# A change to a kernel

A Trainium2 kernel in raw Bass. Each change is traced through the code before it is run; then its result is given, and at the end why.

## The inputs

From the reference program:

~~~python
kernel_name = 'mk_macaron_d1_jaxref_r4_9d4e77'
~~~

The reference program's inputs, by name, type and shape:

~~~text
L0_attn_x: float32 [8, 512, 256]
L0_attn_weight: float32 [4096, 256]
L0_ffn_wqkv: float32 [2, 256, 1536]
L0_ffn_q_scale: float32 [2, 64]
L0_ffn_k_scale: float32 [2, 64]
L0_ffn_wo: float32 [2, 512, 256]
L0_ffn_ln_g: float32 [2, 256]
L0_ffn_ln_b: float32 [2, 256]
L0_ffn_w1: float32 [2, 256, 1364]
L0_ffn_b1: float32 [2, 1364]
L0_ffn_w2: float32 [2, 682, 256]
L0_ffn_b2: float32 [2, 256]
~~~

## The kernel

This version passes the check below. Parts that the changes do not touch are left out, as marked.

~~~python
from contextlib import ExitStack
import numpy as np
import concourse.bass as bass
from concourse import mybir
ALU = mybir.AluOpType
ACT = mybir.ActivationFunctionType
AX = mybir.AxisListType
F32 = mybir.dt.float32
F32R = mybir.dt.float32r
P = 128
B, N, D = 8, 512, 256
NT = N // P
KD = D // P
HEADS, DH = 8, 64
PAIRS = HEADS // 2
INNER = HEADS * DH
HID = int(D * 4 * 2 / 3)
FJ = HID // P
HR = HID - FJ * P
QK_SCALE = 8.0
EPS = 1e-5
LAYERS = 2
ROUNDS = LAYERS * B
GH = 16
# ... lines 25 to 35 stand in the diff
    inv_freq = (f(1.0) / f(10000.0) ** (half / f(DH))).astype(f)
    t = np.arange(N, dtype=f)
    freqs = t[:, None] * inv_freq[None, :]
    freqs = np.concatenate([freqs, freqs], axis=-1)
    base = (half + f(0.4 * DH)) / f(1.4 * DH)
# ... lines 41 to 50 left out
def build(nc, ctx, x, g_w, wqkv, q_scale, k_scale, wo, ln_g, ln_b, w1, b1, w2, b2, tables, out):
    def sb(name, shape, dt=F32, c=ctx):
        return c.enter_context(nc.sbuf_tensor(name, shape, dt))
    def sem(name):
        return ctx.enter_context(nc.semaphore(name))
    def need(eng, s, value):
        if isinstance(value, int) and value <= 0:
            return
        eng.wait_ge(s, value)
    def need_apart(eng, *waits):
        for s, v in waits:
            need(eng, s, v)
            eng.sem_inc(S["apart"], 1)
# ... lines 64 to 66 left out
    x_mid = nc.dram_tensor("x_mid", (2, B, N, D), F32, kind="Internal").ap()
# ... lines 68 to 74 left out
    rope = sb("rope", [P, 4, NT, DH])
    qks = sb("qks", [P, 2, DH])
    lnp = sb("lnp", [P, 2, KD])
    b1t = sb("b1t", [P, 2 * (FJ + 1)])
    wqkv_s = [sb(f"wqkv_{s}", [P, KD, 3 * INNER], F32R) for s in ("hi", "lo")]
    wo_s = [sb(f"wo_{s}", [P, PAIRS, D], F32R) for s in ("hi", "lo")]
    w1_s = [sb(f"w1_{s}", [P, KD, 2 * HID], F32R) for s in ("hi", "lo")]
# ... lines 82 to 84 left out
    m2 = [[flat[:, w, r * N:(r + 1) * N] for r in range(2)] for w in range(2)]
    sq = [flat[:, 2, 0:N], flat[:, 2, N:2 * N]]
    raw = flat.rearrange("p a b -> p (a b)")
    ffn_mem = ExitStack()
# ... lines 89 to 100 left out
    nT = [sb(f"nT_{s}", [P, KD, N], F32R, ffn_mem) for s in ("hi", "lo")]
    turned_qk = sb("turned_qk", [P, 2, 2, INNER], c=ffn_mem)
    m1 = [[turned_qk[:, w, r, :] for r in range(2)] for w in range(2)]
    qT = sb("qT", [P, PAIRS, N], c=ffn_mem)
    kT = sb("kT", [P, PAIRS, N], c=ffn_mem)
# ... lines 106 to 108 left out
    gate = sb("gate", [P, 2, N], c=ffn_mem)
# ... lines 110 to 112 left out
    rinv = sb("rinv", [P, NT, 2 * HEADS], c=ffn_mem)
    rq = sb("rq", [P, 2, NT, HEADS], c=ffn_mem)
    mx = sb("mx", [P, HEADS, NT], c=ffn_mem)
    nb = sb("nb", [P, HEADS, NT], c=ffn_mem)
    zs = sb("zs", [P, HEADS, NT], c=ffn_mem)
    rz = sb("rz", [P, HEADS, NT], c=ffn_mem)
    st = sb("st", [P, NT, 2, 6], c=ffn_mem)
# ... lines 120 to 125 stand in the diff
    gx = [sb(f"gx{r}", [P, NT, D], c=glb_mem) for r in range(2)]
    flat_w1, flat_w2 = [[w_[:].rearrange("p k d -> p (k d)") for w_ in ws] for ws in (w1_s, w2_s)]
    gy0 = [sb(f"gy_{s}", [P, NT, D], F32R, glb_mem)[:] for s in ("hi", "lo")]
    gy = [gy0, [w_[:, 0:NT * D].rearrange("p (t d) -> p t d", d=D) for w_ in flat_w2]]
    goT = [[w_[:, r * KD * N:(r + 1) * KD * N].rearrange("p (c n) -> p c n", n=N) for w_ in flat_w1]
# ... lines 131 to 138 left out
    gmv = sb("gmv", [P, NT, 2], c=glb_mem)
    gve = sb("gve", [P, NT], c=glb_mem)
# ... lines 141 to 146 stand in the diff
    TB = [psum[:, 2, :], psum[:, 3, :]]
    AV = psum[:, 4, :]
    UB = psum[:, 5, :]
    ACC = [psum[:, 6, :], psum[:, 7, :]]
    names = """apart consts x0_in x0_stats x0_var x0_rs x0_z stage
        w_in0 w_in1 w_hi w_lo w_small rope_ok bias_mm bias_ok
# ... lines 153 to 161 stand in the diff
    def stage_end(eng, k):
# ... lines 163 to 186 stand in the diff
        return stage * (W_A + W_F) + (G_CHUNKS if stage >= 2 else 0)
    G_BASE = 2 * (W_A + W_F)
    CHUNK_DMAS = [1, 1, 1, 1, 1, 3] * 2 + [1] * G_CHUNKS + [1, 1, 1, 1, 1, 3] * 2
    def chunk_in(eng, k):
        eng.wait_ge(S[f"w_in{k % 2}"], 16 * sum(CHUNK_DMAS[k % 2:k + 1:2]))
    def weights_done(eng, k):
        eng.wait_ge(S["w_lo"], k)
# ... lines 194 to 215 left out
    def _(sp):
# ... lines 217 to 221 left out
        sp.wait_ge(S["x0_in"], 16 * 2 * B)
        stage_end(sp, 0)
        def chunk(k, dst_src):
            if k >= 2:
                sp.wait_ge(S["w_lo"], k - 1)
            for dst, src in dst_src:
                sp.dma_start(dst, src).then_inc(S[f"w_in{k % 2}"], 16)
# ... lines 229 to 235 stand in the diff
                sp.dma_start(qks[:, i, :], ap[l:l + 1, :].to_broadcast([P, DH])).then_inc(S["w_small"], 16)
            for kt in range(KD):
                chunk(k + kt, [(WBUF[(k + kt) % 2], wqkv[l, kt * P:(kt + 1) * P, :])])
            chunk(k + 2, [(WBUF[(k + 2) % 2][:, 0:PAIRS * D].rearrange("p (k d) -> p k d", d=D),
                           wo[l].rearrange("(k p) d -> p k d", p=P))])
# ... lines 241 to 247 stand in the diff
            b1v = b1t[:].rearrange("p (j c) -> p c j", c=2)
            for c in range(2):
                lo = HID * (1 - c)
                sp.dma_start(b1v[:, c, 0:FJ], b1[l, lo:lo + FJ * P].rearrange("(j p) -> p j", p=P)
# ... lines 252 to 260 left out
        def prep(n, stored):
            waits = [(S["pe_z"], KD * n), (S["act_x"], n)]
            if stored is not None:
                waits.append((S["x_stored"], stored))
            need_apart(sp, *waits)
            sp.dma_start(xnext[:], tokens(stream, n)).then_inc(S["x_in"], 16)
        def f_part(m, final):
            sp.wait_ge(S["dve_wo"], 2 * m + 2)
            need(sp, S["pe_n"], KD * m)
            need(sp, S["dve_w2"], 2 * m)
            sp.dma_start(nrm[1:P, :, P:D], xmid[0:P - 1, :, P:D]).then_inc(S["shift_in"], 16)
            sp.dma_start(nrm[0:1, 1:NT, P:D], xmid[P - 1:P, 0:NT - 1, P:D]).then_inc(S["shift_in"], 16)
            return final
        def f_tail(m, final, call):
            if final:
                need_apart(sp, (S["pe_n"], KD * (m + 1)))
                before = x if call == 0 else x_mid[1]
                sp.dma_start(nrm[:], tokens(before, m - call * ROUNDS - B)).then_inc(S["xold_in"], 16)
            need_apart(sp, (S["dve_w2"], 2 * m + 2))
            if final:
                after = x_mid[0] if call == 0 else out
                sp.dma_start(tokens(after, m - call * ROUNDS - B), xmid[:]).then_inc(S["x_stored"], 16)
# ... lines 283 to 289 stand in the diff
                    prep(n + 1, {"first": None, "loop0": 16 * (n - 1), "loop1": 16 * (n - 6)}[nxt])
                if f is not None:
                    f_tail(f, final, call)
            def last_f(m, call=call):
                f_part(m, True)
# ... lines 295 to 304 stand in the diff
                    sp.dma_start(gx[b][:], tokens(x_mid[0], b)).then_inc(S["g_in"], 16)
                def store(b, r):
# ... lines 307 to 309 left out
                    sp.dma_start(tokens(stream, b + ROUNDS), gout[:]).then_inc(S["g_out"], 16)
# ... lines 311 to 318 left out
                sp.wait_ge(S["g_sum"], 16 * B)
                sp.wait_ge(S["g_out"], 16 * B + 1)
                stage_end(sp, 2)
    @block.gpsimd
    def _(pool):
# ... lines 324 to 338 left out
        def prep(n, stored):
            pass
        def w_a(stage):
# ... lines 342 to 368 stand in the diff
                    hr, s = (hid[:, i % 2, :], P) if i < FJ else (hid_r[0:HR + 1, :], HR + 1)
# ... lines 370 to 376 stand in the diff
                for i in range(NT):
                    a = P if i == 0 else 0
                    last = nc.gpsimd.tensor_scalar(probs[:, h % 3, i, a:], probs[:, h % 3, i, a:], rz[:, h, i:i + 1],
                                                   1.0, ALU.mult, ALU.mult)
                last.then_inc(S["pool_n"], 1)
        for call in range(2):
# ... lines 383 to 389 stand in the diff
                    nc.gpsimd.tensor_tensor(grs[:], gve[:], minus_half[:, 0:NT], ALU.pow).then_inc(S[s_out], 1)
                def sequence(b, r, which):
# ... lines 392 to 407 left out
    def _(act):
# ... lines 409 to 418 left out
        def w_a(stage):
# ... lines 420 to 426 left out
        def w_f(stage):
# ... lines 428 to 436 left out
        def prep(n, stored):
            need(act, S["pe_qkv"], 12 * n)
            for half in range(KD):
                act.wait_ge(S["pe_z"], KD * n + half + 1)
                if half == 0:
# ... lines 442 to 453 stand in the diff
                    if kind in "qk":
                        w = "qk".index(kind)
                        act.wait_ge(S["dve_rope"], 2 * (NT * n + i) + w + 1)
                        if i == 0:
                            need(act, S["pe_p"], 2 * HEADS * n)
                        else:
                            act.wait_ge(S["dve_sum"], 2 * (NT * n + i) - 1 + w)
                        nc.scalar.activation(sq[w], RB[(3 * i + w) % 2], ACT.Square).then_inc(S["act_sq"], 1)
                    if kind == "v":
                        act.wait_ge(S["pe_qkv"], 12 * n + 3 * i + 3)
                        need(act, S["pe_av"], HEADS * n)
                        copy(v_s[0][:, i].rearrange("p a (s d) -> p a s d", s=3)[:, :, ::2, :],
                             RB[(3 * i + 2) % 2].rearrange("p (a s d) -> p a s d", a=PAIRS, s=2)).then_inc(S["act_v"], 1)
                    if kind in "QK":
# ... lines 468 to 470 left out
                        copy((qT, kT)[w][:, :, i * P:(i + 1) * P],
                             TB[(2 * i + w) % 2].rearrange("p (a q) -> p a q", a=PAIRS)).then_inc(S["act_qk"], 1)
                if m is not None:
                    if kind == "n":
                        need(act, S["pe_w1"], 12 * m)
                        for half in range(KD):
                            act.wait_ge(S["pe_n"], KD * m + half + 1)
                            copy(nT[0][:, half, :], TB[half]).then_inc(S["act_n"], 1)
                    if kind == "g":
# ... lines 480 to 483 left out
                        nc.scalar.activation(gate[0:s, i % 2, :], UB[0:s, :], ACT.Gelu,
                                             bias=b1t[0:s, 2 * i:2 * i + 1]).then_inc(S["act_gate"], 1)
                    if kind == "u":
                        hr, s = (hid[:, i % 2, :], P) if i < FJ else (hid_r[0:HR + 1, :], HR + 1)
                        act.wait_ge(S["dve_hid"], (FJ + 1) * m + i + 1)
                        if i < 2:
                            act.wait_ge(S["pe_av"], HEADS * (m + 1))
# ... lines 491 to 497 stand in the diff
                    h = s - 2
                    for half in range(2):
                        act.wait_ge(S["pe_p"], 2 * (HEADS * n + h) + half + 1)
                        if half == 0 and h >= 2:
                            act.wait_ge(S["pe_av"], HEADS * n + h - 1)
                        elif half == 0 and f is not None:
                            act.wait_ge(S["pe_w2"], (FJ + 1) * (f + 1))
                        w = 4 * P if half == 0 else 3 * P
                        copy(pT[0][:, h % 2, half * 4 * P:half * 4 * P + w], TB[half][:, 0:w]).then_inc(S["act_p"], 1)
                if s in AV_OUT:
                    p = AV_OUT.index(s)
                    act.wait_ge(S["pe_av"], HEADS * n + 2 * p + 2)
                    if p >= 2:
                        act.wait_ge(S["pe_wo"], PAIRS * n + p - 1)
                    copy(oT[0][:, p % 2, :], AV).then_inc(S["act_av"], 1)
                if s < HEADS:
                    act.wait_ge(S["dve_nb"], HEADS * n + s + 1)
                    if s == 0:
                        act.wait_ge(S["dve_rq"], n + 1)
                    for i in range(NT):
                        a = P if i == 0 else 0
                        last = nc.scalar.activation(probs[:, s % 3, i, a:], probs[:, s % 3, i, a:], ACT.Exp,
                                                    bias=nb[:, s, i:i + 1], scale=rq[:, 0, i, s:s + 1],
                                                    accum_out=zs[:, s, i:i + 1])
# ... lines 522 to 537 stand in the diff
                    need(act, S["g_o"], KD * G_STEPS * (b - 1))
                    copy(gy[r][0].rearrange("p t d -> p (t d)"), gn[:].rearrange("p t d -> p (t d)")
# ... lines 540 to 574 left out
    def _(dve):
        V = nc.vector
        for b in range(B):
            dve.wait_ge(S["x0_in"], 16 * B)
            for t in range(b * NT, (b + 1) * NT):
                V.bn_stats(st0[:, t, :], x_all[:, t, :]).then_inc(S["x0_stats"], 1)
        dve.wait_ge(S["x0_stats"], B * NT)
        for t in range(B * NT):
            V.bn_aggr(mv0[:, t, :], st0[:, t, :]).then_inc(S["x0_stats"], 1)
        dve.wait_ge(S["x0_stats"], 2 * B * NT)
        V.tensor_scalar(ve0[:], mv0[:, :, 1], EPS, None, ALU.add).then_inc(S["x0_var"], 1)
# ... lines 586 to 590 left out
        def split_lo(k, outs):
            dve.wait_ge(S["w_hi"], k + 1)
            for lo, hi, i, scale in outs:
                if scale is None:
                    last = V.tensor_tensor(lo, i, f32(hi), ALU.subtract)
                else:
                    last = V.scalar_tensor_tensor(lo, i, scale, f32(hi), ALU.mult, ALU.subtract)
            last.then_inc(S["w_lo"], 1)
        def w_a(stage):
# ... lines 600 to 619 left out
        def w_f(stage):
# ... lines 621 to 632 left out
        def prep(n, stored):
            for half in range(KD):
                dve.wait_ge(S["act_z"], KD * n + half + 1)
# ... lines 636 to 643 stand in the diff
                        w = "qk".index(kind)
                        dve.wait_ge(S["pe_qkv"], 12 * n + 3 * i + w + 1)
                        if i < 2:
                            need(dve, S["pe_p"], 2 * HEADS * n)
# ... lines 648 to 655 left out
                        V.tensor_tensor(m2[w][i % 2].rearrange(h232, h=HEADS, s=2), src.rearrange(h232, h=HEADS, s=2)[:, :, ::-1, :],
                                        sin.unsqueeze(1).to_broadcast([P, HEADS, 2, DH // 2]), ALU.mult
                                        ).then_inc(S["dve_rope"], 1)
                    if kind == "v":
                        dve.wait_ge(S["act_v"], NT * n + i + 1)
# ... lines 661 to 666 stand in the diff
                                            sq[w].rearrange("p (h d) -> p h d", h=HEADS), AX.X, ALU.add
# ... lines 668 to 675 stand in the diff
                        for t in range(NT):
# ... lines 677 to 679 left out
                        for t in range(NT):
                            last = V.bn_stats(st[:, t, 1, :], nrm[:, t, P:D])
# ... lines 682 to 684 left out
                            last = V.bn_aggr(mv[:, t, :], st[:, t])
# ... lines 686 to 692 stand in the diff
                                            ALU.subtract, ALU.mult)
                            last = V.tensor_scalar(nrm[:, t, P:D], nrm[:, t, P:D], mv[:, t, 0:1], rs[:, t:t + 1],
                                                   ALU.subtract, ALU.mult)
                        last.then_inc(S["dve_n"], 1)
                    if kind == "n":
                        for half in range(KD):
                            dve.wait_ge(S["act_n"], KD * m + half + 1)
                            V.tensor_tensor(nT[1][:, half, :], TB[half], f32(nT[0][:, half, :]), ALU.subtract
                                            ).then_inc(S["dve_nlo"], 1)
                    if kind == "a":
                        hr, s = (hid[:, i % 2, :], P) if i < FJ else (hid_r[0:HR, :], HR)
# ... lines 704 to 712 stand in the diff
                            ins = V.tensor_tensor(xv, ACC[b], xv, ALU.add)
                            ins.then_inc(S["dve_add" if final else "dve_w2"], 1)
                            if final:
                                continue
                        if final:
                            dve.wait_ge(S["xold_in"], 16 * finals(m))
                            dve.wait_ge(S["dve_add"], 2 * finals(m))
                            for b in range(2):
# ... lines 721 to 727 stand in the diff
            V.tensor_scalar(rq[:, 0], rinv[:, :, 0:HEADS], QK_SCALE, None, ALU.mult)
            V.tensor_scalar(rq[:, 1], rinv[:, :, 0:HEADS], -QK_SCALE, None, ALU.mult).then_inc(S["dve_rq"], 1)
            for s in range(-1, SLOTS):
                if 0 <= s - 1 < HEADS:
                    h = s - 1
                    dve.wait_ge(S["act_exp"], HEADS * n + h + 1)
                    V.reciprocal(rz[:, h, :], zs[:, h, :]).then_inc(S["dve_rz"], 1)
                if 0 <= s - 2 < HEADS:
                    h = s - 2
                    for half in range(2):
                        dve.wait_ge(S["act_p"], 2 * (HEADS * n + h) + half + 1)
                        a, w = half * 4 * P, (4 - half) * P
                        V.tensor_tensor(pT[1][:, h % 2, a:a + w], TB[half][:, 0:w], f32(pT[0][:, h % 2, a:a + w]),
                                        ALU.subtract).then_inc(S["dve_p"], 1)
                if s in AV_OUT:
                    p = AV_OUT.index(s)
                    dve.wait_ge(S["act_av"], PAIRS * n + p + 1)
                    V.tensor_tensor(oT[1][:, p % 2, :], AV, f32(oT[0][:, p % 2, :]), ALU.subtract
                                    ).then_inc(S["dve_av"], 1)
                if s + 1 < HEADS:
                    h = s + 1
                    for half in range(2):
                        waits = [(S["pe_s"], 2 * (HEADS * n + h) + half + 1)]
                        if half == 0 and h == 0:
                            waits.append((S["pe_qk_t"], 2 * NT * (n + 1)))
                        if half == 0 and h >= 3:
                            waits.append((S["pe_p"], 2 * (HEADS * n + h - 2)))
                        need_apart(dve, *waits)
                        for i in (2 * half, 2 * half + 1):
                            a = P if i == 0 else 0
                            last = V.tensor_tensor_reduce(probs[:, h % 3, i, a:],
                                                          RB[half][:, (i % 2) * 2 * P + a:(i % 2 + 1) * 2 * P],
                                                          mask[:, a:], 1.0, -3e38, ALU.add, ALU.max, mx[:, h, i:i + 1])
                        last.then_inc(S["dve_s"], 1)
                    dve.wait_ge(S["dve_s"], 2 * (HEADS * n + h) + 2)
                    if h == 0:
                        dve.wait_ge(S["dve_rq"], n + 1)
# ... lines 765 to 770 stand in the diff
                dve.wait_ge(S["x_stored"], 16 * n)
            for b in range(2):
                V.tensor_tensor(xmid[:, 2 * b:2 * b + 2, :].rearrange("p t d -> p (t d)"), ACC[b],
                                xin[:, 2 * b:2 * b + 2, :].rearrange("p t d -> p (t d)"), ALU.add
                                ).then_inc(S["dve_wo"], 1)
        for call in range(2):
            def finals(m, call=call):
                return m + 1 - B * (call + 1)
# ... lines 779 to 790 stand in the diff
                        last = V.bn_stats(gst[:, t, :], src[:, t, :])
# ... lines 792 to 796 left out
                def variance(b, s_mv, s_var):
                    dve.wait_ge(S[s_mv], b + 1)
                    V.tensor_scalar(gve[:], gmv[:, :, 1], EPS, None, ALU.add).then_inc(S[s_var], 1)
# ... lines 800 to 879 left out
    def _(pe):
        mm, turn = nc.tensor.matmul, nc.tensor.transpose
        stage_end(pe, 0)
        def three(out_, lhs, rhs, start, stop, **kw):
            mm(out_, lhs[0], rhs[0], start=start, stop=False, **kw)
            mm(out_, lhs[1], rhs[0], start=False, stop=False, **kw)
            return mm(out_, lhs[0], rhs[1], start=False, stop=stop, **kw)
        def w_a(stage):
            weights_done(pe, w_base(stage) + W_A)
        def w_f(stage):
# ... lines 890 to 894 left out
            for j in range(FJ + 1):
                s = P if j < FJ else HR
                for c in range(2):
                    lo = HID * (1 - c) + j * P
# ... lines 899 to 904 left out
        def prep(n, stored):
            pe.wait_ge(S["x_in"], 16 * (n + 1))
            for half in range(KD):
                if stored == "inside":
                    pe.wait_ge(S["dve_p"], 2 * (HEADS * n - 1) + half + 1)
# ... lines 910 to 917 stand in the diff
                        w = "qkv".index(kind)
                        k = 3 * i + w
                        if k == 0:
                            pe.wait_ge(S["dve_z"], KD * (n + 1))
                        if k < 2:
                            need(pe, S["dve_s"], 2 * HEADS * n)
                        elif (k - 2) % 3 == 2:
                            pe.wait_ge(S["dve_v"], NT * n + (k - 2) // 3 + 1)
# ... lines 926 to 928 left out
                        for kt in range(KD):
                            last = three(RB[k % 2], [h[:, kt, i * P:(i + 1) * P] for h in hT],
                                         [x_[:, kt, w * INNER:(w + 1) * INNER] for x_ in wqkv_s],
                                         kt == 0, kt == KD - 1)
                        last.then_inc(S["pe_qkv"], 1)
                    if kind in "QK":
                        w = "QK".index(kind)
# ... lines 936 to 956 stand in the diff
                    if kind in "ga":
                        c = "ga".index(kind)
                        s = P if i < FJ else HR
# ... lines 960 to 971 stand in the diff
                        s = P if i < FJ else HR + 1
                        pe.wait_ge(S["pool_u"], (FJ + 1) * m + i + 1)
                        if i == 0:
                            pe.wait_ge(S["dve_wo"], 2 * m + 2)
                        for t in range(NT):
                            last = three(ACC[t // 2][:, (t % 2) * D:(t % 2 + 1) * D],
                                         [u[0:s, i % 2, t * P:(t + 1) * P] for u in pT],
# ... lines 979 to 985 stand in the diff
                    h = s - 2
                    pe.wait_ge(S["pool_n"], HEADS * n + h + 1)
                    for half in range(2):
                        if h == 0:
                            pe.wait_ge(S["act_qk"], 2 * NT * (n + 1))
                        else:
                            pe.wait_ge(S["dve_p"], 2 * (HEADS * n + h - 1) + half + 1)
# ... lines 993 to 1000 left out
                        last.then_inc(S["pe_p"], 1)
                if s + 1 < HEADS:
                    h = s + 1
                    rows = slice((h % 2) * DH, (h % 2 + 1) * DH)
                    if h == 0:
                        pe.wait_ge(S["act_qk"], 2 * NT * (n + 1))
                    for half in range(2):
                        if h:
                            pe.wait_ge(S["dve_s"], 2 * (HEADS * n + h - 1) + half + 1)
                        elif half == 0:
                            pe.wait_ge(S["act_sq"], 2 * NT * (n + 1))
                        else:
                            pe.wait_ge(S["dve_v"], NT * (n + 1))
                        for i in (2 * half, 2 * half + 1):
                            a = P if i == 0 else 0
                            last = mm(RB[half][:, (i % 2) * 2 * P + a:(i % 2 + 1) * 2 * P],
# ... lines 1017 to 1024 stand in the diff
                    pe.wait_ge(S["dve_p"], 2 * (HEADS * n + h) + 2)
                    if h == 0:
                        pe.wait_ge(S["dve_v"], NT * (n + 1))
                    if h % 2 == 0:
                        need(pe, S["dve_av"], PAIRS * n + p)
                    for j in range(NT):
                        w = 2 * P if j < NT - 1 else P
                        last = three(AV[:, j * P:j * P + w], [v[:, j, p, c:c + P] for v in v_s],
# ... lines 1033 to 1038 stand in the diff
                    if p == 0 and f is not None:
                        pe.wait_ge(S["dve_w2"], 2 * (f + 1))
                    for t in range(NT):
                        last = three(ACC[t // 2][:, (t % 2) * D:(t % 2 + 1) * D],
                                     [o[:, p % 2, t * P:(t + 1) * P] for o in oT], [w_[:, p, :] for w_ in wo_s],
                                     p == 0 and t % 2 == 0, p == PAIRS - 1, skip_group_check=True)
                    last.then_inc(S["pe_wo"], 1)
        for call in range(2):
# ... lines 1047 to 1053 stand in the diff
                    pe.wait_ge(S["g_pack"], 4 * b + pp // 2 + 1)
                    for side in range(2):
                        need(pe, S["g_tc"], GH * b + 2 * (pp - 1) + side + 1)
# ... lines 1057 to 1112 left out
        args.append(nc.dram_tensor(name, a.shape, mybir.dt.from_np(a.dtype), kind="ExternalInput").ap())
# ... lines 1114 to 1119 left out
~~~

## The check

Each version is built for the chip and then run in the instruction-level simulator with its race detector on. The run must end, and the outputs must be finite and agree with the reference within bounds. A version can fail by a data race, a semaphore race, a deadlock, NaN or inf, wrong values, a read of memory that it has not written, or a refusal by the build. The simulator fills memory that was never written with NaN and refuses most reads of bytes that still belong to an earlier tile. The race detector takes semaphore waits and drains, with what follows from them, as order. Queue order serves between TensorE's matmuls and transposes, except in the row-tile case below; on another engine it does not order a compute instruction's write after an earlier compute instruction's read, whatever the distance. It also counts as data races, when nothing orders them, two engines on one PSUM bank and 32-partition quadrant, reads included; two matmuls from different row tiles of one tiling mode into one bank and quadrant; and two Pool instructions in which different Q7 cores both read or both write the same 16 partitions, the cores being counted from each operand's start partition. A wait on an engine's compute instruction covers its earlier compute instructions. Most reads of SBUF or PSUM bytes last written under another tensor's name are refused, padding included.

## Change 1, to the kernel above

~~~diff
--- before.py
+++ after.py
@@ -25,11 +25,12 @@
 GS = D // GH
 GSCALE = float(GS) ** -0.5
 MASKED = -1e37
-PHASE1 = ("q0 k0 v0 q1 k1 v1 n0 g0 Q0 q2 a0 K0 k2 g1 u0 v2 Q1 a1 q3 g2 K1 k3 w0 u1 a2 v3 g3 Q2 w1 u2 "
-          "a3 K2 g4 w2 u3 a4 Q3 g5 w3 u4 a5 K3 w4 u5 w5").split()
+PHASE1 = ("s0 q1 l0 x0 b0 k1 c0 v1 Q0 s1 q2 b1 j0 K0 k2 n0 c1 Q1 v2 g0 K1 s2 a0 q3 g1 u0 b2 k3 a1 c2 g2 "
+          "v3 u1 w0 a2 s3 Q2 u2 g3 K2 b3 w1 a3 u3 c3 g4 Q3 w2 a4 K3 u4 g5 w3 a5 u5 w4 w5 e0").split()
 SLOTS = 12
 AV_OUT = (5, 7, 9, 11)
 PREP = 9
+EARLY = {10: ["q0"], 11: ["k0", "v0"]}
 def rotary_tables():
     f = np.float32
     half = np.arange(0, DH, 2, dtype=f)
@@ -120,6 +121,8 @@
     mv = sb("mv", [P, NT, 2], c=ffn_mem)
     ve = sb("ve", [P, NT], c=ffn_mem)
     rs = sb("rs", [P, NT], c=ffn_mem)
+    wbuf = sb("wbuf", [P, 3 * INNER], c=ffn_mem)
+    WBUF = [wbuf[:], kT[:].rearrange("p a n -> p (a n)")[:, 0:3 * INNER]]
     ffn_mem.close()
     glb_mem = ExitStack()
     gw = [sb(f"gw_{s}", [P, GH * KD, D], F32R, glb_mem) for s in ("hi", "lo")]
@@ -141,6 +144,7 @@
     grs = sb("grs", [P, NT], c=glb_mem)
     gn = sb("gn", [P, NT, D], c=glb_mem)
     gout = sb("gout", [P, NT, D], c=glb_mem)
+    G_WBUF = [raw[:, 0:3 * INNER], raw[:, 3 * INNER:6 * INNER]]
     glb_mem.close()
     psum = ctx.enter_context(nc.psum_tensor("psum", [P, 8, N], F32))
     RB = [psum[:, 0, :], psum[:, 1, :]]
@@ -153,9 +157,9 @@
         x_in x_stored shift_in xold_in
         pe_z pe_qkv pe_qk_t pe_s pe_p pe_av pe_wo pe_n pe_w1 pe_w2
         act_x act_z act_sq act_v act_qk act_exp act_p act_av act_n act_gate act_u
-        dve_z dve_rope dve_sum dve_ssq dve_v dve_rq dve_add dve_red dve_s dve_nb dve_rz dve_p dve_av dve_wo
+        dve_z dve_rope dve_sum dve_ssq dve_v dve_rq dve_add dve_ksum dve_k dve_s dve_nb dve_rz dve_p dve_av dve_wo
         dve_st dve_mv dve_var dve_n dve_nlo dve_hid dve_w2
-        pool_r pool_q pool_m pool_k pool_n pool_rs pool_u
+        pool_r pool_q pool_n pool_rs pool_u
         g_in g_sum g_out g_st g_mv g_var g_rs g_y g_yhi g_ylo g_pack g_t g_tc g_s g_exp g_hi g_lo g_o g_ohi g_olo
         g_rz g_w g_acc g_st2 g_mv2 g_var2 g_rs2 g_z""".split()
     S = {n: sem(n) for n in names}
@@ -163,24 +167,30 @@
         eng.drain().then_inc(S["stage"], 1)
         eng.wait_ge(S["stage"], 5 * (k + 1))
     block = ctx.enter_context(nc.Block())
-    def rounds(eng, call, prep, a_round, w_a, w_f, last_f):
+    def before(step, kinds):
+        earlier = [x_ for x_ in PHASE1[:PHASE1.index(step)] if x_[0] in kinds]
+        return earlier[-1] if earlier else None
+    def rounds(eng, call, prep, early, a_round, w_a, w_f, last_f):
         n0 = call * ROUNDS
         w_a(2 * call)
         w_f(2 * call)
         prep(n0, None)
-        a_round(n0, f=None, final=False, nxt="first")
-        a_round(n0 + 1, f=n0, final=False, nxt="loop0")
-        with eng.Fori(n0 + 2, n0 + B) as n:
-            a_round(n, f=n - 1, final=False, nxt="loop0")
+        first_steps = sum(EARLY.values(), [])
+        early(n0, first_steps)
+        a_round(n0, f=None, final=False, nxt="first", ahead=True)
+        a_round(n0 + 1, f=n0, final=False, nxt="loop0", ahead=True)
+        with eng.Fori(n0 + 2, n0 + B - 1) as n:
+            a_round(n, f=n - 1, final=False, nxt="loop0", ahead=True)
+        a_round(n0 + B - 1, f=n0 + B - 2, final=False, nxt="loop0", ahead=False)
         w_a(2 * call + 1)
-        a_round(n0 + B, f=n0 + B - 1, final=False, nxt="loop1")
+        early(n0 + B, first_steps)
+        a_round(n0 + B, f=n0 + B - 1, final=False, nxt="loop1", ahead=True)
         w_f(2 * call + 1)
         with eng.Fori(n0 + B + 1, n0 + ROUNDS - 1) as n:
-            a_round(n, f=n - 1, final=True, nxt="loop1")
-        a_round(n0 + ROUNDS - 1, f=n0 + ROUNDS - 2, final=True, nxt=None)
+            a_round(n, f=n - 1, final=True, nxt="loop1", ahead=True)
+        a_round(n0 + ROUNDS - 1, f=n0 + ROUNDS - 2, final=True, nxt=None, ahead=False)
         last_f(n0 + ROUNDS - 1)
     W_A, W_F = 3, 3
-    WBUF = [raw[:, 0:3 * INNER], raw[:, 3 * INNER:6 * INNER]]
     G_CHUNKS = 8
     G_COLS = GH * KD // G_CHUNKS
     def w_base(stage):
@@ -229,7 +239,7 @@
         def w_a(stage):
             l, k = stage % LAYERS, w_base(stage)
             if stage:
-                sp.wait_ge(S["pe_p"], 2 * HEADS * B * stage)
+                sp.wait_ge(S["dve_rope"], 2 * NT * B * stage)
                 sp.wait_ge(S["pe_s"], 2 * HEADS * B * stage)
             sp.dma_start(rope[:], tables).then_inc(S["w_small"], 16)
             for i, ap in enumerate((q_scale, k_scale)):
@@ -241,7 +251,7 @@
         def w_f(stage):
             l, k = stage % LAYERS, w_base(stage) + W_A
             if stage % LAYERS:
-                sp.wait_ge(S["pe_p"], 2 * HEADS * (B * stage + 1))
+                sp.wait_ge(S["pe_s"], 2 * HEADS * (B * stage + 1))
                 sp.wait_ge(S["dve_w2"], 2 * B * stage)
             sp.dma_start(lnp[:, 0, :], ln_g[l].rearrange("(k p) -> p k", p=P)).then_inc(S["w_small"], 16)
             sp.dma_start(lnp[:, 1, :], ln_b[l].rearrange("(k p) -> p k", p=P)).then_inc(S["w_small"], 16)
@@ -283,7 +293,7 @@
             else:
                 sp.dma_start(tokens(stream, m + B), xmid[:]).then_inc(S["x_stored"], 16)
         for call in range(2):
-            def a_round(n, f, final, nxt, call=call):
+            def a_round(n, f, final, nxt, ahead, call=call):
                 if f is not None:
                     f_part(f, final)
                 if nxt:
@@ -295,10 +305,10 @@
                 f_tail(m, True, call)
                 sp.wait_ge(S["x_stored"], 16 * (m + 1))
                 stage_end(sp, 1 + 2 * call)
-            rounds(sp, call, prep, a_round, w_a, w_f, last_f)
+            rounds(sp, call, prep, lambda n, todo: None, a_round, w_a, w_f, last_f)
             if call == 0:
                 for c in range(G_CHUNKS):
-                    chunk(G_BASE + c, [(WBUF[(G_BASE + c) % 2][:, 0:G_COLS * D].rearrange("p (k d) -> p k d", d=D),
+                    chunk(G_BASE + c, [(G_WBUF[(G_BASE + c) % 2][:, 0:G_COLS * D].rearrange("p (k d) -> p k d", d=D),
                                         g_w[c * G_COLS * P:(c + 1) * G_COLS * P, :].rearrange("(k p) d -> p k d", p=P))])
                 sp.sem_inc(S["g_out"], 1)
                 for b in range(2):
@@ -342,27 +352,21 @@
             pass
         def w_f(stage):
             pass
-        def phase1(n, m):
-            for step in PHASE1:
+        def phase1(n, m, todo=PHASE1):
+            for step in todo:
                 kind, i = step[0], int(step[1])
-                if kind == "k" and n is not None:
+                if kind == "b" and n is not None:
                     r = i % 2
                     pool.wait_ge(S["dve_rope"], 2 * (NT * n + i) + 1)
                     nc.gpsimd.tensor_tensor(m1[0][r], m1[0][r], m2[0][r], ALU.add).then_inc(S["pool_q"], 1)
-                    pool.wait_ge(S["dve_rope"], 2 * (NT * n + i) + 2)
-                    nc.gpsimd.tensor_tensor(m1[1][r], m1[1][r], m2[1][r], ALU.add).then_inc(S["pool_m"], 1)
+                if kind == "s" and n is not None:
                     pool.wait_ge(S["dve_ssq"], NT * n + i + 1)
                     need(pool, S["act_exp"], HEADS * n)
                     nc.gpsimd.tensor_tensor(rinv[:, i, :], ssq[:, i, :], minus_half[:], ALU.pow
                                             ).then_inc(S["pool_r"], 1)
-                    pool.wait_ge(S["pool_r"], NT * n + i + 1)
-                    pool.wait_ge(S["pool_m"], NT * n + i + 1)
-                    kv = m1[1][r].rearrange("p (h d) -> p h d", h=HEADS)
-                    nc.gpsimd.tensor_tensor(kv, kv, rinv[:, i, HEADS:2 * HEADS].unsqueeze(2).to_broadcast([P, HEADS, DH]),
-                                            ALU.mult).then_inc(S["pool_k"], 1)
                 if m is None:
                     continue
-                if kind == "v" and i == 0:
+                if kind == "l":
                     pool.wait_ge(S["dve_var"], m + 1)
                     nc.gpsimd.tensor_tensor(rs[:], ve[:], minus_half[:, 0:NT], ALU.pow).then_inc(S["pool_rs"], 1)
                 if kind == "u":
@@ -370,7 +374,9 @@
                     pool.wait_ge(S["act_u"], (FJ + 1) * m + i + 1)
                     nc.gpsimd.tensor_tensor(pT[1][0:s, i % 2, 0:N], hr, f32(pT[0][0:s, i % 2, 0:N]), ALU.subtract
                                             ).then_inc(S["pool_u"], 1)
-        def a_round(n, f, final, nxt):
+        def early(n, todo):
+            phase1(n, None, todo)
+        def a_round(n, f, final, nxt, ahead):
             phase1(n, f)
             for h in range(HEADS):
                 need_apart(pool, (S["dve_rz"], HEADS * n + h + 1))
@@ -383,7 +389,7 @@
             def last_f(m, call=call):
                 phase1(None, m)
                 stage_end(pool, 1 + 2 * call)
-            rounds(pool, call, prep, a_round, w_a, w_f, last_f)
+            rounds(pool, call, prep, early, a_round, w_a, w_f, last_f)
             if call == 0:
                 def power(s_in, s_out, b):
                     pool.wait_ge(S[s_in], b + 1)
@@ -442,12 +448,11 @@
                     copy(hT[0][:, 0, :], TB[0]).then_inc(S["act_z"], 1)
                 else:
                     copy(hT[0][:, 1, 1:N], TB[1][:, 0:N - 1]).then_inc(S["act_z"], 1)
-        def phase1(n, m):
-            tb = 0
-            for step in PHASE1:
+        def phase1(n, m, todo=PHASE1):
+            for step in todo:
                 kind, i = step[0], int(step[1])
                 if n is not None:
-                    if kind == "q" and i == 0:
+                    if kind == "x":
                         act.wait_ge(S["x_in"], 16 * (n + 1))
                         need(act, S["dve_wo"], 2 * n)
                         copy(xin[:], xnext[:]).then_inc(S["act_x"], 1)
@@ -491,7 +496,9 @@
                         else:
                             act.wait_ge(S["pe_w2"], (FJ + 1) * m + i - 1)
                         copy(pT[0][0:s, i % 2, 0:N], hr).then_inc(S["act_u"], 1)
-        def a_round(n, f, final, nxt):
+        def early(n, todo):
+            phase1(n, None, todo)
+        def a_round(n, f, final, nxt, ahead):
             phase1(n, f)
             for s in range(SLOTS):
                 if 0 <= s - 2 < HEADS:
@@ -522,16 +529,18 @@
                     last.then_inc(S["act_exp"], 1)
                 if s == PREP and nxt:
                     prep(n + 1, None)
+                if s in EARLY and ahead:
+                    early(n + 1, EARLY[s])
         for call in range(2):
             def last_f(m, call=call):
                 phase1(None, m)
                 stage_end(act, 1 + 2 * call)
-            rounds(act, call, prep, a_round, w_a, w_f, last_f)
+            rounds(act, call, prep, early, a_round, w_a, w_f, last_f)
             if call == 0:
                 for c in range(G_CHUNKS):
                     k = G_BASE + c
                     split_hi(k, [(gw[0][:, c * G_COLS:(c + 1) * G_COLS, :].rearrange("p k d -> p (k d)"),
-                                  WBUF[k % 2][:, 0:G_COLS * D], None)])
+                                  G_WBUF[k % 2][:, 0:G_COLS * D], None)])
                 weights_done(act, G_BASE + G_CHUNKS)
                 def y_hi(b, r):
                     act.wait_ge(S["g_y"], b + 1)
@@ -636,8 +645,8 @@
                 a = half
                 V.tensor_tensor(hT[1][:, half, a:N], TB[half][:, 0:N - a], f32(hT[0][:, half, a:N]), ALU.subtract
                                 ).then_inc(S["dve_z"], 1)
-        def phase1(n, m, final):
-            for step in PHASE1:
+        def phase1(n, m, final, todo=PHASE1):
+            for step in todo:
                 kind, i = step[0], int(step[1])
                 if n is not None:
                     if kind in "qk":
@@ -661,6 +670,7 @@
                         v3 = [v[:, i].rearrange("p a (s d) -> p a s d", s=3)[:, :, ::2, :] for v in v_s]
                         V.tensor_tensor(v3[1], RB[(3 * i + 2) % 2].rearrange("p (a s d) -> p a s d", a=PAIRS, s=2),
                                         f32(v3[0]), ALU.subtract).then_inc(S["dve_v"], 1)
+                    if kind == "s":
                         for w in range(2):
                             dve.wait_ge(S["act_sq"], 2 * (NT * n + i) + w + 1)
                             V.tensor_reduce(ssq[:, i, w * HEADS:(w + 1) * HEADS],
@@ -668,8 +678,17 @@
                                             ).then_inc(S["dve_sum"], 1)
                         dve.wait_ge(S["dve_sum"], 2 * (NT * n + i) + 2)
                         V.tensor_scalar(ssq[:, i, :], ssq[:, i, :], 1e-24, None, ALU.max).then_inc(S["dve_ssq"], 1)
+                    if kind == "c":
+                        kr = m1[1][i % 2]
+                        dve.wait_ge(S["dve_rope"], 2 * (NT * n + i) + 2)
+                        V.tensor_tensor(kr, kr, m2[1][i % 2], ALU.add).then_inc(S["dve_ksum"], 1)
+                        dve.wait_ge(S["dve_ksum"], NT * n + i + 1)
+                        dve.wait_ge(S["pool_r"], NT * n + i + 1)
+                        kv = kr.rearrange("p (h d) -> p h d", h=HEADS)
+                        V.tensor_tensor(kv, kv, rinv[:, i, HEADS:2 * HEADS].unsqueeze(2).to_broadcast([P, HEADS, DH]),
+                                        ALU.mult).then_inc(S["dve_k"], 1)
                 if m is not None:
-                    if kind == "v" and i == 0:
+                    if kind == "l":
                         need(dve, S["pe_n"], KD * m)
                         V.memset(nrm[0:1, 0, P:D], 0.0).then_inc(S["dve_st"], 1)
                         dve.wait_ge(S["dve_wo"], 2 * m + 2)
@@ -686,7 +705,7 @@
                         last.then_inc(S["dve_mv"], 1)
                         dve.wait_ge(S["dve_mv"], m + 1)
                         V.tensor_scalar(ve[:], mv[:, :, 1], EPS, None, ALU.add).then_inc(S["dve_var"], 1)
-                    if kind == "k" and i == 1:
+                    if kind == "j":
                         dve.wait_ge(S["pool_rs"], m + 1)
                         for t in range(NT):
                             V.tensor_scalar(nrm[:, t, 0:P], xmid[:, t, 0:P], mv[:, t, 0:1], rs[:, t:t + 1],
@@ -704,9 +723,9 @@
                         dve.wait_ge(S["act_gate"], (FJ + 1) * m + i + 1)
                         dve.wait_ge(S["pe_w1"], 12 * m + 2 * i + 2)
                         need(dve, S["pool_u"], (FJ + 1) * m + max(i - 1, 0))
-                        V.scalar_tensor_tensor(hr, UB[0:s, :], b1t[0:s, 2 * i + 1:2 * i + 2], gate[0:s, i % 2, :],
+                        V.scalar_tensor_tensor(hr, AV[0:s, :], b1t[0:s, 2 * i + 1:2 * i + 2], gate[0:s, i % 2, :],
                                                ALU.add, ALU.mult).then_inc(S["dve_hid"], 1)
-                    if kind == "w" and i == FJ:
+                    if kind == "e":
                         dve.wait_ge(S["pe_w2"], (FJ + 1) * (m + 1))
                         for b in range(2):
                             xv = xmid[:, 2 * b:2 * b + 2, :].rearrange("p t d -> p (t d)")
@@ -721,7 +740,9 @@
                                 xv = xmid[:, 2 * b:2 * b + 2, :].rearrange("p t d -> p (t d)")
                                 V.scalar_tensor_tensor(xv, xv, 0.5, nrm[:, 2 * b:2 * b + 2, :].rearrange("p t d -> p (t d)"),
                                                        ALU.mult, ALU.add).then_inc(S["dve_w2"], 1)
-        def a_round(n, f, final, nxt):
+        def early(n, todo):
+            phase1(n, None, False, todo)
+        def a_round(n, f, final, nxt, ahead):
             phase1(n, f, final)
             dve.wait_ge(S["pool_r"], NT * (n + 1))
             need(dve, S["act_exp"], HEADS * n)
@@ -765,6 +786,8 @@
                     V.tensor_tensor(nb[:, h, :], mx[:, h, :], rq[:, 1, :, h], ALU.mult).then_inc(S["dve_nb"], 1)
                 if s == PREP and nxt:
                     prep(n + 1, None)
+                if s in EARLY and ahead:
+                    early(n + 1, EARLY[s])
             dve.wait_ge(S["pe_wo"], PAIRS * (n + 1))
             dve.wait_ge(S["act_x"], n + 1)
             if f is not None:
@@ -779,12 +802,12 @@
             def last_f(m, call=call):
                 phase1(None, m, True)
                 stage_end(dve, 1 + 2 * call)
-            rounds(dve, call, prep, a_round, w_a, w_f, last_f)
+            rounds(dve, call, prep, early, a_round, w_a, w_f, last_f)
             if call == 0:
                 for c in range(G_CHUNKS):
                     k = G_BASE + c
                     g2 = [g[:, c * G_COLS:(c + 1) * G_COLS, :].rearrange("p k d -> p (k d)") for g in gw]
-                    split_lo(k, [(g2[1], g2[0], WBUF[k % 2][:, 0:G_COLS * D], None)])
+                    split_lo(k, [(g2[1], g2[0], G_WBUF[k % 2][:, 0:G_COLS * D], None)])
                 dve.wait_ge(S["w_lo"], G_BASE + G_CHUNKS)
                 def statistics(b, src, s_st, s_mv):
                     for t in range(NT):
@@ -910,8 +933,8 @@
                 for t in range(NT):
                     last = turn(TB[half][:, t * P:(t + 1) * P], xnext[:, t, half * P:(half + 1) * P], ident[:])
                 last.then_inc(S["pe_z"], 1)
-        def phase1(n, m):
-            for step in PHASE1:
+        def phase1(n, m, todo=PHASE1):
+            for step in todo:
                 kind, i = step[0], int(step[1])
                 if n is not None:
                     if kind in "qkv":
@@ -936,21 +959,26 @@
                         if w == 0:
                             pe.wait_ge(S["pool_q"], NT * n + i + 1)
                         else:
-                            pe.wait_ge(S["pool_k"], NT * n + i + 1)
-                        if i:
-                            pe.wait_ge(S["act_qk"], 2 * (NT * n + i - 1) + w + 1)
-                        elif m is not None:
+                            pe.wait_ge(S["dve_k"], NT * n + i + 1)
+                        last_use = before(step, kind if m is None else kind + "n")
+                        if last_use is None:
+                            need(pe, S["dve_p"], 2 * HEADS * n)
+                        elif last_use[0] == "n":
                             pe.wait_ge(S["dve_nlo"], KD * m + w + 1)
                         else:
-                            need(pe, S["dve_p"], 2 * HEADS * n)
+                            pe.wait_ge(S["act_qk"], 2 * (NT * n + i - 1) + w + 1)
                         for a in range(PAIRS):
                             last = turn(TB[w][:, a * P:(a + 1) * P], m1[w][i % 2][:, a * P:(a + 1) * P], ident[:])
                         last.then_inc(S["pe_qk_t"], 1)
                 if m is not None:
                     if kind == "n":
                         pe.wait_ge(S["dve_n"], m + 1)
-                        pe.wait_ge(S["dve_p"], 2 * HEADS * (m + 1))
+                        last_use = [before(step, kind_) for kind_ in "QK"]
+                        if n is None or last_use[1] is None:
+                            pe.wait_ge(S["dve_p"], 2 * HEADS * (m + 1))
                         for half in range(KD):
+                            if n is not None and last_use[half] is not None:
+                                pe.wait_ge(S["act_qk"], 2 * (NT * n + int(last_use[half][1])) + half + 1)
                             for t in range(NT):
                                 last = turn(TB[half][:, t * P:(t + 1) * P], nrm[:, t, half * P:(half + 1) * P], ident[:])
                             last.then_inc(S["pe_n"], 1)
@@ -960,12 +988,14 @@
                         if c == 0:
                             if i == 0:
                                 pe.wait_ge(S["dve_nlo"], KD * m + 2)
-                            need(pe, S["dve_hid"], (FJ + 1) * m + i)
+                            need(pe, S["act_gate"], (FJ + 1) * m + i)
+                        elif i == 0:
+                            pe.wait_ge(S["dve_av"], PAIRS * (m + 1))
                         else:
-                            pe.wait_ge(S["act_gate"], (FJ + 1) * m + i + 1)
+                            pe.wait_ge(S["dve_hid"], (FJ + 1) * m + i)
                         lo = HID * (1 - c) + i * P
                         for kt in range(KD):
-                            last = three(UB[0:s, :], [w_[:, kt, lo:lo + s] for w_ in w1_s], [h[:, kt, :] for h in nT],
+                            last = three((UB, AV)[c][0:s, :], [w_[:, kt, lo:lo + s] for w_ in w1_s], [h[:, kt, :] for h in nT],
                                          kt == 0, kt == KD - 1)
                         last.then_inc(S["pe_w1"], 1)
                     if kind == "w":
@@ -979,7 +1009,9 @@
                                          [w_[0:s, i, :] for w_ in w2_s],
                                          i == 0 and t % 2 == 0, i == FJ, skip_group_check=True)
                         last.then_inc(S["pe_w2"], 1)
-        def a_round(n, f, final, nxt):
+        def early(n, todo):
+            phase1(n, None, todo)
+        def a_round(n, f, final, nxt, ahead):
             phase1(n, f)
             for s in range(-1, SLOTS):
                 if 0 <= s - 2 < HEADS:
@@ -1017,8 +1049,6 @@
                                       qT[rows, h // 2, i * P:(i + 1) * P], kT[rows, h // 2, (i - 1) * P + a:(i + 1) * P],
                                       start=True, stop=True)
                         last.then_inc(S["pe_s"], 1)
-                if s == PREP and nxt:
-                    prep(n + 1, "inside")
                 if 0 <= s - 3 < HEADS:
                     h = s - 3
                     p, c = h // 2, (h % 2) * DH
@@ -1033,6 +1063,10 @@
                                      [x_[:, h % 2, 2 * j * P:2 * j * P + w] for x_ in pT],
                                      h % 2 == 0 and j == 0, h % 2 == 1 and j == NT - 1, skip_group_check=True)
                     last.then_inc(S["pe_av"], 1)
+                if s == PREP and nxt:
+                    prep(n + 1, "inside")
+                if s in EARLY and ahead:
+                    early(n + 1, EARLY[s])
                 if s in AV_OUT:
                     p = AV_OUT.index(s)
                     pe.wait_ge(S["dve_av"], PAIRS * n + p + 1)
@@ -1047,7 +1081,7 @@
             def last_f(m, call=call):
                 phase1(None, m)
                 stage_end(pe, 1 + 2 * call)
-            rounds(pe, call, prep, a_round, w_a, w_f, last_f)
+            rounds(pe, call, prep, early, a_round, w_a, w_f, last_f)
             if call == 0:
                 weights_done(pe, G_BASE + G_CHUNKS)
                 def turn_pair(b, pp):
~~~

### Trace

1. The hunks, in order.
 - PHASE1 is reordered with new steps s, l, x, b, c, j, e. EARLY puts q0 in slot 10 and k0, v0 in slot 11 of the previous round.
 - `wbuf` (6144 B per partition) is new; WBUF becomes `wbuf` and part of `kT`. G_WBUF keeps the old `raw` area for the global stage.
 - Semaphores: pool_m, pool_k, dve_red go; dve_ksum, dve_k come.
 - `rounds` gains `early` and `ahead`, and round n0+B-1 is peeled.
 - SP: w_a waits dve_rope, w_f waits pe_s, each in place of pe_p.
 - Pool: the k work shrinks to b (q sum) and s (pow). ACT: x0 is split off, early is added. DVE: s, c, l, j, e; `a` reads AV (bank 4).
 - PE: TB waits come from `before`, g writes UB (bank 5), a writes AV, prep moves after the AV block, early is added.

2. Early steps and RB (banks 0, 1). q0 of round n+1 on PE waits `dve_z` KD*(n+2) and `dve_s` 2*HEADS*(n+1). The last scores are issued in slot 6, prep in slot 9, so both are reachable before slot 10. v0 reuses RB[0]; its own wait is in left-out lines 926-928, code that is not altered. The k order stays q, k, v per i, so k1 (k=4) waits `dve_v` NT*n+1 for v0, and k2 waits dve_v NT*n+2. In the next round's scores, RB[0] waits all act_sq (k3 is its last user) and RB[1] waits dve_v for v3. RB is ordered.

3. Do the early writes hit live probs? m2 and sq lie in `flat`, which the names suggest is probs. DVE has `need(dve, S["pe_p"], 2 * HEADS * n)` with n+1, and ACT has the same at i == 0. Head 7's pe_p is issued in PE slot 9, ahead of early, so the wait is satisfiable and covers pool_n and Exp. v0 writes v_s after `pe_av` HEADS*(n+1), whose last increment comes in PE slot 10, ahead of v0 in slot 11. These reads are finished.

4. Slots 9 to 11 for a cycle. PE slot 9: P transposes of head 7, AV h=6 (waits dve_av 4n+3), prep, wo. DVE in slot 9 reaches AV_OUT after head 7's act_p, which needs only PE's first block. PE slot 11 runs k0, v0, then waits dve_av 4n+4; ACT and DVE run AV_OUT ahead of early in that slot, needing pe_av 8n+8 from PE slot 10. v0's RB[0] readers, ACT and DVE on q0, ran in slot 10. No cycle is met.

5. TB (banks 2, 3) with sequence Q0 K0 n0 Q1 K1 Q2. Q0: `before` gives None, hence dve_p 2*HEADS*n; prep's later z use is covered because PE q0 already waited dve_z. K0: None as well, since n0 stands after it. n0: half 0 waits act_qk 8n+1 (Q0), half 1 waits 8n+2 (K0). Q1 and K1 see n0 and wait dve_nlo 2m+1 and 2m+2. Q2 sees Q1, with act_qk 8n+3. With m None, Q1 sees Q0. In last_f, n is None and dve_p is waited. Every reuse has its wait.

6. Is AV free for `a`? a0 waits `dve_av` PAIRS*(m+1), all reads of the previous round; a(i) waits dve_hid 6m+i. The next AV product follows w5, which waits pool_u 6, act_u, dve_hid of a5. Among the PHASE1 steps UB now has only the Gelu reader, and g(i) waits act_gate 6m+i. PE's g(i) lost its wait on dve_hid i: can Gelu g2 overwrite gate[0] before a0 has read it? PE runs a1 ahead of g2, and a1 waits dve_hid 6m+1, so g2's pe_w1 is after a0. For g5 the same chain gives a3. Covered.

7. k path. DVE c(i) waits dve_rope, then dve_ksum, then pool_r, and scales in place; PE K(i) waits dve_k. m1 and m2 are reused at i+2 after K(i): K0 stands before k2 and K1 before k3, with Q0 before q2, and the increment order of pe_qk_t is unchanged. The exact reuse wait lies in left-out lines 648-655. sq[w] at i waits dve_sum 2(4n+i)-1+w, and s(i-1) precedes q(i) in the list. The first s0 is fed by early.

8. Cross-engine order in phase 1. Pool: s0 l0 b0 s1 b1 s2 u0 b2 u1 s3 u2 b3 u3 u4 u5. DVE l0 gives dve_var before q2 needs Q0, so b0 behind l0 is harmless. a2 needs u0, a3 u1; u2 needs w0, u3 w1, u4 w2, u5 w3; all are earlier in the list. s3 on Pool needs DVE past a2, and a2 needs only pool_u 1. c3 needs s3, which precedes u2. act_x at x0 still precedes SP's prep(n+1) demand without needing it. No circular wait.

9. Staging in kT. w_a(1) waits pe_s 128, all readers of kT in rounds 0 to 7, and dve_rope 64 for the rope table; round 7 has ahead=False, so no rope of round 8 is counted. wqkv reads precede those scores on PE. ACT's later K0 write to kT follows DVE's split (w_lo after w_hi) through dve_k. w_f(1) waits pe_s 144: scores of round 8 are done, and the early steps of round 9 leave kT alone. Does dropping pe_p free anything? It guarded `raw`, no longer staged there, and dve_w2 still covers the FFN weights. Chunk parities hold: bases 0, 6, 20, 26 are even; k=0 and k=1 fill both 1536-column buffers first.

10. G_WBUF in raw follows stage_end 1, with every engine drained. Global stage parity starts at 12, even, matching CHUNK_DMAS. wbuf bytes are rewritten by DMA under their own name before being read.

11. w_f's PE bias product (lines 890-904) names its bank in unseen lines, and it now runs after early has v0 in RB. The printed lines do not decide this. The space total likewise cannot be formed, with several allocations left out.

12. Operands: DVE reads AV as one PSUM input with gate in SBUF; Pool touches only SBUF. Removed semaphores have no printed user left; `before` in SP's f_tail is a local name. The riskiest new accesses are a(i) in bank 4 and staging in kT, closed by `pe.wait_ge(S["dve_av"], PAIRS * (m + 1))` and the pe_s waits. No printed line yields a fault, so a pass is expected, with the hidden bias bank and the space as remaining doubts.

Verdict before the run: it passes the check (chance of passing: 80 in 100).

### Result

The version passed the check.

## Why change 1 passed

A near version failed with a data race:

~~~text
RaceCondition: Single-core race (core 0)
READ(rope) without proper synchronization with prior op WRITE(rope) that updates w_small to 160, but this READ only waited on w_small >= 144. The prior op is SDMA packets on HWDGE queue of SP (qSPDynamicHW) engines 0,1,2,3,4,5,6,7,8,9,10,11,12,13,14,15 (#63 on engine 0).
Prior Instruction I-167 :  SP DMACopy wait:S[pe_s]>=128 out=[dt.float32@rope_set:[[1024, 128], [1, 1024]]] in=[dt.float32@rotary_set:[[1024, 128], [1, 1024]]] queue=qSPDynamicHW mode=Copy oob_is_err=True cce_op=AluOpType.bypass single_packet=False ant_dge_precooked=True  update:S[w_small]+=16
[cut]
~~~

From that version to this one (the hunks that bear on the fault; 13 others are left out):

~~~diff
--- before.py
+++ after.py
@@ -173,18 +176,20 @@
         w_f(2 * call)
         prep(n0, None)
-        early(n0, sum(EARLY.values(), []))
-        a_round(n0, f=None, final=False, nxt="first")
-        a_round(n0 + 1, f=n0, final=False, nxt="loop0")
-        with eng.Fori(n0 + 2, n0 + B) as n:
-            a_round(n, f=n - 1, final=False, nxt="loop0")
+        first_steps = sum(EARLY.values(), [])
+        early(n0, first_steps)
+        a_round(n0, f=None, final=False, nxt="first", ahead=True)
+        a_round(n0 + 1, f=n0, final=False, nxt="loop0", ahead=True)
+        with eng.Fori(n0 + 2, n0 + B - 1) as n:
+            a_round(n, f=n - 1, final=False, nxt="loop0", ahead=True)
+        a_round(n0 + B - 1, f=n0 + B - 2, final=False, nxt="loop0", ahead=False)
         w_a(2 * call + 1)
-        a_round(n0 + B, f=n0 + B - 1, final=False, nxt="loop1")
+        early(n0 + B, first_steps)
+        a_round(n0 + B, f=n0 + B - 1, final=False, nxt="loop1", ahead=True)
         w_f(2 * call + 1)
         with eng.Fori(n0 + B + 1, n0 + ROUNDS - 1) as n:
-            a_round(n, f=n - 1, final=True, nxt="loop1")
-        a_round(n0 + ROUNDS - 1, f=n0 + ROUNDS - 2, final=True, nxt=None)
+            a_round(n, f=n - 1, final=True, nxt="loop1", ahead=True)
+        a_round(n0 + ROUNDS - 1, f=n0 + ROUNDS - 2, final=True, nxt=None, ahead=False)
         last_f(n0 + ROUNDS - 1)
     W_A, W_F = 3, 3
-    WBUF = [raw[:, 0:3 * INNER], raw[:, 3 * INNER:6 * INNER]]
     G_CHUNKS = 8
     G_COLS = GH * KD // G_CHUNKS
@@ -235,5 +240,5 @@
             l, k = stage % LAYERS, w_base(stage)
             if stage:
-                sp.wait_ge(S["pe_p"], 2 * HEADS * B * stage)
+                sp.wait_ge(S["dve_rope"], 2 * NT * B * stage)
                 sp.wait_ge(S["pe_s"], 2 * HEADS * B * stage)
             sp.dma_start(rope[:], tables).then_inc(S["w_small"], 16)
@@ -782,5 +787,5 @@
                 if s == PREP and nxt:
                     prep(n + 1, None)
-                if s in EARLY and nxt:
+                if s in EARLY and ahead:
                     early(n + 1, EARLY[s])
             dve.wait_ge(S["pe_wo"], PAIRS * (n + 1))
~~~

The change moves `q0`, `k0` and `v0` of the next round into slots 10 and 11. DVE's `q0` and `k0` use the rope table, and SP reloads that table with `sp.dma_start(rope[:], tables)` at each stage. The riskiest place is therefore round `n0 + B - 1`, whose early steps would belong to the next stage.

The passing version gives that round `ahead=False` and calls `early(n0 + B, first_steps)` after `w_a(2 * call + 1)`. SP waits `S["dve_rope"], 2 * NT * B * stage`, which is 64 at stage 1: all rope steps of rounds 0 to 7 and none of round 8.

The near version tested `if s in EARLY and nxt`, and round 7 had `nxt="loop0"`. Its early steps for round 8 thus preceded `w_a(1)`, while I-167 waited `pe_s>=128`. The message fits: stage 0 issues nine small loads (144), the stage 1 rope load makes 160, and the read waited only for 144. The reader is likely DVE's early `q0` or `k0` of round 8; the cut message does not name it.

The rule, from the message and the DMA skill page, is that data loaded by a DMA has landed once its full semaphore count has arrived, and here the read had waited only for 144, short of the 160. DVE's own wait in `w_a` is left out.

The trace in hindsight. The forecast was right. Step 9 decided it: SP's rope reload waits `dve_rope` 64, and "round 7 has ahead=False, so no rope of round 8 is counted". It did not spell out the reading side, that `early` for round 8 now follows `w_a` on DVE. Steps 2, 7 and 11 lean on left-out lines: `v0`'s own wait, the reuse wait for `m1` and `m2`, and the bank of the bias product. The pass settles the doubts about that bank and about space for this check only; the chip was not run.

To carry over. When steps of the next round are pulled into the current one, check the round at a stage boundary: the early steps must come after the reload of every table they read, and the reload must come after all the old readers, with no wait that needs a new one.
